# A change to a kernel

A Trainium2 kernel in raw Bass. Each change is traced through the code before it is run; then its result is given, and at the end why.

## The inputs

From the reference program:

~~~python
kernel_name = 'mk_adj_ffn_d1_adj_r2_2343b5'
~~~

The reference program's inputs, by name, type and shape:

~~~text
x: float32 [2048, 512]
adj: float32 [2048, 2048]
L0_gnn_W: float32 [8, 512, 64]
L0_gnn_a1: float32 [8, 64]
L0_gnn_a2: float32 [8, 64]
L0_gnn_W1: float32 [256, 512]
L0_gnn_b1: float32 [256]
L0_gnn_W2: float32 [128, 256]
L0_gnn_b2: float32 [128]
L0_gnn_W3: float32 [256, 128]
L0_gnn_b3: float32 [256]
L0_gnn_W4: float32 [512, 256]
L0_gnn_b4: float32 [512]
L0_ffn_gate_W: float32 [512, 8]
L0_ffn_gate_b: float32 [8]
L0_ffn_expert_W: float32 [8, 512, 512]
L0_ffn_expert_b: float32 [8, 512]
~~~

## The kernel

This version passes the check below. Parts that the changes do not touch are left out, as marked.

~~~python
from contextlib import ExitStack
import concourse.bass as bass
from concourse import mybir
ALU = mybir.AluOpType
ACT = mybir.ActivationFunctionType
AX = mybir.AxisListType
F32 = mybir.dt.float32
F32R = mybir.dt.float32r
BF16 = mybir.dt.bfloat16
RMAX = bass.bass_isa.ReduceOp.max
P = 128
N = 2048
F = 512
H = 8
D = 64
DX = D + 1
NT = N // P
KF = F // P
CH = 512
NC = N // CH
TC = CH // P
E = 8
# ... lines 23 to 32 left out
def layer_kernel(nc, x, adj_t, w, a1, a2, w1, b1, w2, b2, w3, b3, w4, b4,
                 gate_w, gate_b, expert_w, expert_b, ident, head_pick, before, out):
    with ExitStack() as whole:
        def sb(stack, name, shape, dt=F32):
            return stack.enter_context(nc.sbuf_tensor(name, shape, dt))
        def ps(stack, name, shape, dt=F32):
            return stack.enter_context(nc.psum_tensor(name, shape, dt))
        def sem(name):
            return whole.enter_context(nc.semaphore(name))
        carried = sem("carried")
        id_sb = sb(whole, "id_sb", [P, P])
        x_tiles = x.rearrange("(t p) f -> p t f", p=P)
        out_tiles = out.rearrange("(t p) f -> p t f", p=P)
        adj_tiles = adj_t.rearrange("(t p) i -> p t i", p=P)
        num = sb(whole, "num", [P, NT, H, DX])
        colsum = sb(whole, "colsum", [P, H, DX])
        attention = ExitStack()
        scale = sb(attention, "scale", [P, NT, H, 2])
        adj_bf = sb(attention, "adj_bf", [P, 2, NT, CH], BF16)
        steep_d = sb(attention, "steep_d", [P, NT, H])
        s_rows3 = sb(attention, "s_rows3", [96, N], BF16)
        pick = sb(attention, "pick", [96, H + 1, P], BF16)
        adj_in = sb(attention, "adj_in", [P, 2, CH])
        rows = adj_bf[0:2 * H, 1].rearrange("p t i -> p (t i)").bitcast(F32)[:, 0:N]
        with ExitStack() as st:
            xs = sb(st, "xs", [P, NT, F])
# ... lines 59 to 64 stand in the diff
            a_in = sb(st, "a_in", [P, 2, F])
            wa_prod = sb(st, "wa_prod", [P, KF, F])
            wa = sb(st, "wa", [P, KF, 2 * H])
            wa_hi = sb(st, "wa_hi", [P, KF, 2 * H], F32R)
            wa_lo = sb(st, "wa_lo", [P, KF, 2 * H], F32R)
            stats = sb(st, "stats", [P, TC, 6])
            mv = sb(st, "mv", [P, TC, 2])
            rstd = sb(st, "rstd", [P, TC])
            half = sb(st, "half", [P, TC])
            eps = sb(st, "eps", [P, TC])
            p_x = ps(st, "p_x", [P, KF, CH])
            p_wh = ps(st, "p_wh", [P, 2, F])
# ... lines 77 to 83 stand in the diff
            xt_done, xhi_done, xlo_done = sem("xt_done"), sem("xhi_done"), sem("xlo_done")
            wh_done, wh_out, rows_done, rows_out = sem("wh_done"), sem("wh_out"), sem("rows_done"), sem("rows_out")
            ones_done = sem("ones_done")
            with nc.Block() as block:
                @block.sync
                def _(sp):
                    for g in range(2):
                        sp.dma_start(xs[:, g * TC:(g + 1) * TC, :], x_tiles[:, g * TC:(g + 1) * TC, :]).then_inc(x_in[g], 16)
                    sp.dma_start(id_sb[:], ident).then_inc(id_in, 16)
                    sp.dma_start(w_raw[:], w.rearrange("(k p) c -> p k c", p=P)).then_inc(w_in, 16)
                    sp.dma_start(a_in[:, 0, :], a1.partition_broadcast(P)).then_inc(a_in_s, 16)
                    sp.dma_start(a_in[:, 1, :], a2.partition_broadcast(P)).then_inc(a_in_s, 16)
# ... lines 96 to 105 stand in the diff
                    pool.memset(eps[:], LN_EPS).then_inc(half_done, 1)
                    pool.memset(num[:, :, :, D:DX], 1.0).then_inc(ones_done, 1)
                    pool.memset(colsum[:, :, D:DX], float(N)).then_inc(ones_done, 1)
                    pool.wait_ge(half_done, 2)
                    def group(k):
                        pool.wait_ge(mean_done, TC * (k + 1))
                        pool.tensor_tensor(rstd[:], mv[:, :, 1], eps[:], ALU.add).then_inc(var_done, 1)
                        pool.wait_ge(var_done, k + 1)
                        pool.tensor_tensor(rstd[:], rstd[:], half[:], ALU.pow).then_inc(rstd_done, 1)
# ... lines 115 to 122 stand in the diff
                        k = gg * 2 + b
                        dve.wait_ge(x_in[b], 16 * (gg + 1))
                        dve.sem_inc(carried, 1)
                        for u in range(TC):
                            dve.bn_stats(stats[:, u, :], xs[:, bass.ds(k * TC + u, 1), :].rearrange("p a f -> p (a f)")).then_inc(wa_step, 1)
                        for u in range(TC):
                            dve.wait_ge(wa_step, k * TC + u + 5)
                            dve.sem_inc(carried, 1)
                            dve.bn_aggr(mv[:, u, :], stats[:, u, :]).then_inc(mean_done, 1)
                        dve.wait_ge(rstd_done, k + 1)
                        for u in range(TC):
                            xv = xs[:, bass.ds(k * TC + u, 1), :].rearrange("p a f -> p (a f)")
                            dve.tensor_scalar(xn[:, u, :], xv, mv[:, u, 0:1], rstd[:, u:u + 1], ALU.subtract, ALU.mult).then_inc(xn_done, 1)
                        for f in range(KF):
                            dve.wait_ge(xhi_done, k * KF + f + 1)
                            dve.tensor_tensor(xt_lo[:, b, f, :], p_x[:, f, :], xt_hi[:, b, f, :].bitcast(F32),
                                              ALU.subtract).then_inc(xlo_done, 1)
                    dve.wait_ge(w_in, 16)
                    dve.wait_ge(a_in_s, 32)
                    for i in range(2):
                        if i:
                            dve.wait_ge(wa_step, 2)
                        dve.tensor_tensor(wa_prod[:], w_raw[:], a_in[:, i:i + 1, :].broadcast_to([P, KF, F]),
                                          ALU.mult).then_inc(wa_step, 1)
                        dve.wait_ge(wa_step, 2 * i + 1)
                        dve.tensor_reduce(wa[:, :, i * H:(i + 1) * H], wa_prod[:].rearrange("p k (h d) -> p k h d", h=H),
                                          AX.X, ALU.add).then_inc(wa_step, 1)
# ... lines 150 to 177 left out
                def _(pe):
                    pe.wait_ge(id_in, 16)
                    def turn(k):
                        for u in range(TC):
                            pe.wait_ge(xn_done, k * TC + u + 1)
                            for f in range(KF):
                                mm = pe.transpose(p_x[:, f, u * P:(u + 1) * P],
                                                  xn[:, u, f * P:(f + 1) * P], id_sb[:])
                                if u == TC - 1:
                                    mm.then_inc(xt_done, 1)
                    def products(k, b, first):
# ... lines 189 to 191 left out
                        for n, (l, r) in enumerate([(wa_hi, xt_hi), (wa_hi, xt_lo), (wa_lo, xt_hi)]):
                            for f in range(KF):
                                mm = pe.matmul(p_rows[:], l[:, f, :], r[:, b, f, :], start=(n + f == 0), stop=(n == 2 and f == KF - 1))
                        mm.then_inc(rows_done, 1)
                        for u in range(TC):
                            if not (first and u < 2):
                                pe.wait_ge(wh_out, k * TC + u - 1)
                            for f in range(KF):
                                hi, lo = (t[:, b, f, u * P:(u + 1) * P] for t in (xt_hi, xt_lo))
                                pe.matmul(p_wh[:, u % 2, :], hi, w_hi[:, f, :], start=(f == 0), stop=False)
                                pe.matmul(p_wh[:, u % 2, :], hi, w_lo[:, f, :], start=False, stop=False)
                                mm = pe.matmul(p_wh[:, u % 2, :], lo, w_hi[:, f, :], start=False, stop=(f == KF - 1))
# ... lines 204 to 216 left out
        with ExitStack() as st:
# ... lines 218 to 237 left out
            with nc.Block() as block:
# ... lines 239 to 249 left out
                def _(pe):
                    for t in range(NT):
                        mm = pe.transpose(p_sd[:, t, :], rows[:, t * P:(t + 1) * P], id_sb[0:2 * H, 0:2 * H])
                    mm.then_inc(sd_done, 1)
                    pe.wait_ge(ones_s, 1)
                    for t in range(NT):
                        mm = pe.matmul(p_cs[:], ones[:], num[:, t, :, 0:D], start=(t == 0), stop=(t == NT - 1))
                    mm.then_inc(cs_done, 1)
                @block.vector
                def _(dve):
# ... lines 260 to 277 left out
                    with dve.Fori(0, NT) as t:
                        for s in range(2):
                            dve.wait_ge(cut1, 2 * t + s + 1)
                            dve.wait_ge(cut3, 2 * t + s + 1)
                            first = uv[:, bass.ds(t, 1), :, s, 0, :].rearrange("p a h d -> p (a h) d")
# ... lines 283 to 298 left out
                def _(pool):
# ... lines 300 to 302 left out
                    with pool.Fori(0, NT) as t:
                        for s in range(2):
                            pool.wait_ge(rest1, 2 * t + s + 1)
                            pool.tensor_tensor(wgt[:, 0, s], num[:, bass.ds(t, 1), :, :].rearrange("p a h d -> p (a h) d"),
                                               ex[:, s, bass.ds(t, 1), :].rearrange("p a h -> p (a h)").unsqueeze(2).broadcast_to([P, H, DX]),
                                               ALU.mult).then_inc(wgt_done, 1)
                @block.scalar
                def _(act):
                    act.wait_ge(zero_s, 1)
                    act.activation(s_rows3[0:H, :], rows[0:H, :], ACT.Copy).then_inc(p1_s, 1)
# ... lines 313 to 318 left out
                    with act.Fori(0, NT) as t:
                        for s in range(2):
                            act.wait_ge(wgt_done, 2 * t + s + 1)
                            act.activation(uv[:, bass.ds(t, 1), :, s, 0, :].rearrange("p a h d -> p (a h) d"),
                                           wgt[:, 0, s], ACT.Copy).then_inc(cut1, 1)
                        for s in range(2):
                            act.wait_ge(rest1, 2 * t + s + 3)
                            act.activation(uv[:, bass.ds(t, 1), :, s, 1, :].rearrange("p a h d -> p (a h) d"),
                                           wgt[:, 1, s], ACT.Copy).then_inc(cut2, 1)
                    act.wait_ge(pick_s, 16)
                    act.activation(pick[:], pick_in[:].rearrange("p (h c) -> p h c", h=H), ACT.Copy).then_inc(pickb_s, 1)
                    act.wait_ge(rest_s, 2)
                    act.activation(s_rows3[32:32 + H, :], part2[:], ACT.Copy).then_inc(p2_s, 1)
        RB = 2
        HT = NG * TC
        with ExitStack() as st:
            m1 = sb(st, "m1", [P, NG, JG, CH], BF16)
# ... lines 336 to 341 stand in the diff
            s_ready, relu_done, m1_ready, m1_used, m0_ready = (
                sem("s_ready"), sem("relu_done"), sem("m1_ready"), sem("m1_used"), sem("m0_ready"))
            tiles_done, acc_read, sums_used, scaled, fill_s = (
                sem("tiles_done"), sem("acc_read"), sem("sums_used"), sem("scaled"), sem("fill_s"))
            DXX = 2 * PARTS * DX
            def heads(eng, body):
                with eng.Fori(0, NC // 2) as cc:
                    for cb in range(2):
                        with eng.Fori(0, H // 2) as hh:
                            for hb in range(2):
                                body((cc * 2 + cb) * H + hh * 2 + hb, cc * 2 + cb, hh * 2 + hb, hb, cb)
            with nc.Block() as block:
                @block.sync
                def _(sp):
                    for c in range(1, NC):
                        with sp.Fori(0, NT // 2) as j:
                            sp.wait_ge(conv_done, (c - 1) * (NT // 2) + 1 + j)
                            sp.dma_start(adj_in[:], adj_tiles[:, bass.ds(j * 2, 2), c * CH:(c + 1) * CH]).then_inc(adj_in_s, 16)
                @block.gpsimd
                def _(pool):
                    pool.sem_inc(conv_done, 1)
                    pool.sem_inc(sums_used, 3)
                    def scale_head(n, c, h, hb):
                        pool.wait_ge(acc_read, TC * n + 2 * TC)
# ... lines 366 to 374 stand in the diff
                        for h in range(H):
                            if c < NC - 1:
                                pool.wait_ge(adj_in_s, (c * H + 1 + h) * 16)
                                pool.tensor_scalar(adj_bf[:, (c + 1) % 2, h * 2:(h + 1) * 2, :], adj_in[:], 0.0, None,
                                                   ALU.is_gt).then_inc(conv_done, 1)
                            scale_head(h + c * H, c, h, h % 2)
                @block.scalar
                def _(act):
                    act.sem_inc(relu_done, 2 * NG * JG)
                    def body(n, c, h, hb, cb):
                        act.wait_ge(s_ready, n + 1)
                        for g in range(NG):
                            act.wait_ge(m1_used, n * NG + g + 1)
                            act.wait_ge(m0_ready, n * NG + g + 1)
                            for j in range(JG):
                                t = g * JG + j
                                act.activation(m1[:, g, j, :], p_s[:, hb, :], ACT.Relu, scale=STEEP,
                                               bias=steep_d[:, t, bass.ds(h, 1)]).then_inc(relu_done, 1)
                    heads(act, body)
                @block.vector
                def _(dve):
                    dve.sem_inc(m0_ready, NG)
                    dve.memset(fill[:], 0.0).then_inc(fill_s, 1)
                    def evacuate(n, hb):
                        dve.wait_ge(sums_used, n + 1)
# ... lines 400 to 417 left out
                def _(pe):
# ... lines 419 to 423 left out
                    pe.matmul(p_s[:, 0, :], pick[:, 0, :], s_rows3[:, 0:CH], start=True, stop=True).then_inc(s_ready, 1)
                    def body(n, c, h, hb, cb):
                        for g in range(NG):
                            if g == 1:
                                pe.wait_ge(relu_done, n * NG * JG + 2 * NG * JG)
                                pe.matmul(p_s[:, 1 - hb, :], pick[:, bass.ds(h + 1, 1), :].rearrange("p a c -> p (a c)"),
                                          s_rows3[:, bass.ds(c * CH, CH)], start=True, stop=True).then_inc(s_ready, 1)
                            pe.wait_ge(m1_ready, n * NG + g + 1)
                            for i in range(TC):
                                if g == 0:
                                    pe.wait_ge(acc_read, n * TC + i + 1)
                                for j in range(JG):
                                    mm = pe.matmul(p_acc[:, i, 0:DXX // 2], m1[:, g, j, i * P:(i + 1) * P],
                                                   uv[:, g * JG + j, bass.ds(h, 1), 0].rearrange("p a k d -> p (a k d)"),
                                                   start=(g == 0 and j == 0), stop=False, skip_group_check=True)
                            mm.then_inc(m1_used, 1)
                            pe.wait_ge(m0_ready, n * NG + g + 1 + NG)
                            for i in range(TC):
                                for j in range(JG):
                                    mm = pe.matmul(p_acc[:, i, DXX // 2:DXX], m0[:, g % RB, j, i * P:(i + 1) * P],
                                                   uv[:, g * JG + j, bass.ds(h, 1), 1].rearrange("p a k d -> p (a k d)"),
                                                   start=False, stop=(g == NG - 1 and j == JG - 1), skip_group_check=True)
                                mm.then_inc(tiles_done, 1)
                    heads(pe, body)
        attention.close()
        late = ExitStack()
# ... lines 450 to 456 stand in the diff
            for name, src, k, m_ in layers:
                cut[name] = (sb(st, name + "_hi", [P, k // P, m_], F32R), sb(st, name + "_lo", [P, k // P, m_], F32R))
            b1_sb, b2_sb, b3_sb = sb(st, "b1_sb", [P, F1 // P]), sb(st, "b2_sb", [P, F2 // P]), sb(st, "b3_sb", [P, F3 // P])
            b4_sb = sb(st, "b4_sb", [P, F])
            h_sb = sb(st, "h_sb", [P, TC, F])
            e_sb = sb(st, "e_sb", [P, TC, F])
            et_hi = sb(st, "et_hi", [P, KF, CH], F32R)
            et_lo = sb(st, "et_lo", [P, KF, CH], F32R)
# ... lines 465 to 472 stand in the diff
            rstd = sb(st, "rstd2", [P, TC])
            half = sb(st, "half2", [P, TC])
# ... lines 475 to 502 stand in the diff
                    for i, (name, src, k, m_) in enumerate(layers):
                        sp.dma_start(raw[name], src.rearrange("(k p) m -> p k m", p=P)).then_inc(raw_in[i], 16)
# ... lines 505 to 643 stand in the diff
            ew_lo = sb(st, "ew_lo", [P, 2, KF, F], F32R)
# ... lines 645 to 663 stand in the diff
                @block.sync
                def _(sp):
                    for dst, src in ((gb_sb[:], gate_b.partition_broadcast(P)), (tri[:], before.partition_broadcast(P)), (eb_sb[:], expert_b)):
                        sp.dma_start(dst, src).then_inc(small_in, 16)
                    ew = expert_w.rearrange("e (k p) f -> e p k f", p=P)
                    with sp.Fori(0, E // 2) as ee:
                        for b in range(2):
                            sp.wait_ge(ewlo_s, ee * 2 + b + 1)
                            sp.dma_start(raw_w[:, b], ew[bass.ds(ee * 2 + b, 1)].rearrange("e p k f -> p (e k) f")).then_inc(ew_in[b], 16)
                    for t in range(NT):
                        sp.wait_ge(y_read, RING + (E) * NT + t + 1)
                        sp.dma_start(out_tiles[:, t, :], x2[:, t, :]).then_inc(out_s, 16)
                    sp.wait_ge(out_s, 16 * NT)
                @block.gpsimd
                def _(pool):
                    pool.sem_inc(ewlo_s, 2)
                    with pool.Fori(0, E // 2) as ee:
                        for b in range(2):
                            pool.wait_ge(ewhi_s, ee * 2 + b + 1)
                            pool.tensor_tensor(ew_lo[:, b], raw_w[:, b], ew_hi[:, b].bitcast(F32), ALU.subtract).then_inc(ewlo_s, 1)
                @block.scalar
                def _(act):
                    def cut_hi(ee, b):
                        act.wait_ge(ew_in[b], 16 * (ee + 1))
                        act.wait_ge(y_done, ee * 2 * NT + b * NT + 2 * NT)
                        act.activation(ew_hi[:, b], raw_w[:, b], ACT.Copy).then_inc(ewhi_s, 1)
                    act.sem_inc(y_done, 3 * NT)
                    for b in range(2):
                        cut_hi(0, b)
                    act.wait_ge(sc_step, 7)
                    act.activation(pr[:], pr[:], ACT.Exp).then_inc(ex2_s, 1)
                    with act.Fori(1, E // 2) as ee:
                        for b in range(2):
                            cut_hi(ee, b)
                @block.vector
                def _(dve):
                    steps = [0]
                    def step(ins):
                        steps[0] += 1
# ... lines 703 to 710 stand in the diff
                    step(dve.tensor_tensor(gt[:], other, own, ALU.is_gt))
                    step(dve.tensor_tensor(eq[:], other, own, ALU.is_equal))
                    ones_before = tri[:].rearrange("p (e f) -> p e f", e=E).unsqueeze(1).broadcast_to([P, NT, E, E])
                    step(dve.tensor_tensor(eq[:], eq[:], ones_before, ALU.mult))
                    step(dve.tensor_reduce(col[:, 0, :], sc[:], AX.X, ALU.max))
                    step(dve.tensor_tensor(pr[:], sc[:], col[:, 0, :].unsqueeze(2).broadcast_to([P, NT, E]), ALU.subtract))
                    step(dve.tensor_tensor(gt[:], gt[:], eq[:], ALU.add))
                    step(dve.tensor_reduce(rank[:], gt[:], AX.X, ALU.add))
                    step(dve.tensor_scalar(rank[:], rank[:], float(TOPK), None, ALU.is_lt))
                    dve.wait_ge(ex2_s, 1)
                    step(dve.tensor_reduce(col[:, 1, :], pr[:], AX.X, ALU.add))
                    step(dve.reciprocal(col[:, 1, :], col[:, 1, :]))
                    step(dve.tensor_tensor(pr[:], pr[:], col[:, 1, :].unsqueeze(2).broadcast_to([P, NT, E]), ALU.mult))
                    step(dve.scalar_tensor_tensor(pr[:], pr[:], W_THRES, rank[:], ALU.max, ALU.mult))
                    step(dve.tensor_reduce(col[:, 2, :], pr[:], AX.X, ALU.add))
                    step(dve.tensor_scalar(col[:, 2, :], col[:, 2, :], float(TOPK), None, ALU.mult))
                    step(dve.reciprocal(col[:, 3, :], col[:, 2, :]))
                    step(dve.tensor_tensor(pr[:], pr[:], col[:, 3, :].unsqueeze(2).broadcast_to([P, NT, E]), ALU.mult))
                    def expert(e, first):
                        for t in range(NT):
                            dve.wait_ge(y_done, e * NT + t + 1 + 3 * NT)
                            if not first:
                                dve.wait_ge(y_read, (e - 1) * NT + t + 1 + RING)
                            dve.scalar_tensor_tensor(x2[:, t, :], p_y[:, t % RING, :], pr[:, t, bass.ds(e, 1)], x2[:, t, :],
                                                     ALU.mult, ALU.add).then_inc(y_read, 1)
                    dve.sem_inc(y_read, RING)
                    expert(0, True)
                    for t4 in range(NC):
                        dve.wait_ge(ct_done, t4 + 1)
                        dve.tensor_copy(comb_t[:, t4 * CH:(t4 + 1) * CH], p_c[:, t4 % 3, :]).then_inc(ct_out, 1)
                    with dve.Fori(1, E) as e:
                        expert(e, False)
                    for t in range(NT):
                        dve.wait_ge(y_done, E * NT + t + 1 + 3 * NT)
                        dve.wait_ge(y_read, (E - 1) * NT + t + 1 + RING)
# ... lines 746 to 754 stand in the diff
                            pe.wait_ge(y_read, e * NT + t + 1)
                            for f in range(KF):
                                hi, lo = x2t_hi[:, f, t * P:(t + 1) * P], x2t_lo[:, f, t * P:(t + 1) * P]
                                pe.matmul(p_y[:, t % RING, :], hi, ew_hi[:, b, f, :], start=(f == 0), stop=False)
                                pe.matmul(p_y[:, t % RING, :], hi, ew_lo[:, b, f, :], start=False, stop=False)
                                mm = pe.matmul(p_y[:, t % RING, :], lo, ew_hi[:, b, f, :], start=False, stop=(f == KF - 1))
                            mm.then_inc(y_done, 1)
                    expert(0, 0)
                    pe.wait_ge(sc_step, 18)
                    for t in range(NT):
                        if t == 3 * TC:
                            pe.wait_ge(ct_out, 1)
                        mm = pe.transpose(p_c[:, t // TC % 3, t % TC * P:(t % TC + 1) * P], pr[:, t, :], id_sb[:])
                        if t % TC == TC - 1:
                            mm.then_inc(ct_done, 1)
                    expert(1, 1)
                    with pe.Fori(1, E // 2) as ee:
                        for b in range(2):
                            expert(ee * 2 + b, b)
                    pe.wait_ge(ct_out, NC)
                    for t in range(NT):
                        pe.wait_ge(y_read, E * NT + t + 1)
                        pe.matmul(p_y[:, t % RING, :], comb_t[:, t * P:(t + 1) * P], eb_sb[:], start=True, stop=True).then_inc(y_done, 1)
# ... lines 778 to 813 left out
~~~

## The check

Each version is built for the chip and then run in the instruction-level simulator with its race detector on. The run must end, and the outputs must be finite and agree with the reference within bounds. A version can fail by a data race, a semaphore race, a deadlock, NaN or inf, wrong values, a read of memory that it has not written, or a refusal by the build. The simulator fills memory that was never written with NaN and refuses most reads of bytes that still belong to an earlier tile.

## Change 1, to the kernel above

~~~diff
--- before.py
+++ after.py
@@ -59,6 +59,7 @@
             xt_hi = sb(st, "xt_hi", [P, 2, KF, CH], F32R)
             xt_lo = sb(st, "xt_lo", [P, 2, KF, CH], F32R)
             xn = sb(st, "xn", [P, TC, F])
+            adj_in2 = sb(st, "adj_in2", [P, 2, CH])
             w_raw = sb(st, "w_raw", [P, KF, F])
             w_hi = sb(st, "w_hi", [P, KF, F], F32R)
             w_lo = sb(st, "w_lo", [P, KF, F], F32R)
@@ -77,7 +78,7 @@
             p_rows = ps(st, "p_rows", [2 * H, CH])
             id_in, w_in, a_in_s = sem("id_in"), sem("w_in"), sem("a_in_s")
             x_in = [sem("x_in0"), sem("x_in1")]
-            a0_in, a0_read = sem("a0_in"), sem("a0_read")
+            a0_in, a0_read = [sem("a0_in0"), sem("a0_in1")], sem("a0_read")
             whi_done, wlo_done, wa_step, wa_cut = sem("whi_done"), sem("wlo_done"), sem("wa_step"), sem("wa_cut")
             half_done, var_done, mean_done, rstd_done, xn_done = (
                 sem("half_done"), sem("var_done"), sem("mean_done"), sem("rstd_done"), sem("xn_done"))
@@ -96,10 +97,10 @@
                     for g in range(2, NC):
                         sp.wait_ge(x_in[g % 2], 16)
                         sp.dma_start(xs[:, g * TC:(g + 1) * TC, :], x_tiles[:, g * TC:(g + 1) * TC, :]).then_inc(x_in[g % 2], 16)
-                    sp.dma_start(adj_in[:], adj_tiles[:, 0:2, 0:CH]).then_inc(a0_in, 16)
-                    with sp.Fori(1, NT // 2) as j:
-                        sp.wait_ge(a0_read, j)
-                        sp.dma_start(adj_in[:], adj_tiles[:, bass.ds(j * 2, 2), 0:CH]).then_inc(a0_in, 16)
+                    for j in range(NT // 2):
+                        if j >= 2:
+                            sp.wait_ge(a0_read, j - 1)
+                        sp.dma_start((adj_in, adj_in2)[j % 2][:], adj_tiles[:, j * 2:(j + 1) * 2, 0:CH]).then_inc(a0_in[j % 2], 16)
                 @block.gpsimd
                 def _(pool):
                     pool.memset(half[:], -0.5).then_inc(half_done, 1)
@@ -115,8 +116,8 @@
                     with pool.Fori(0, NC) as k:
                         group(k)
                     for j in range(NT // 2):
-                        pool.wait_ge(a0_in, 16 * (j + 1))
-                        pool.tensor_scalar(adj_bf[:, 0, j * 2:(j + 1) * 2, :], adj_in[:], 0.0, None, ALU.is_gt).then_inc(a0_read, 1)
+                        pool.wait_ge(a0_in[j % 2], 16 * (j // 2 + 1))
+                        pool.tensor_scalar(adj_bf[:, 0, j * 2:(j + 1) * 2, :], (adj_in, adj_in2)[j % 2][:], 0.0, None, ALU.is_gt).then_inc(a0_read, 1)
                 @block.vector
                 def _(dve):
                     def group(gg, b):
@@ -336,6 +337,8 @@
             m0 = sb(st, "m0", [P, RB, JG, CH], BF16)
             sums = sb(st, "sums", [P, 2, TC, 2, DX])
             fill = sb(st, "fill", [P, CH], BF16)
+            empty = sb(st, "empty", [P, TC])
+            mean = sb(st, "mean", [P, TC, DX])
             p_acc = ps(st, "p_acc", [P, TC, CH])
             p_s = ps(st, "p_s", [P, 2, CH])
             adj_in_s, conv_done = sem("adj_in_s"), sem("conv_done")
@@ -366,9 +369,16 @@
                         pool.tensor_tensor(sums[:, hb], sums[:, hb],
                                            scale[:, c * TC:(c + 1) * TC, h, :].unsqueeze(3).broadcast_to([P, TC, 2, DX]),
                                            ALU.mult).then_inc(scaled, 1)
-                        pool.wait_ge(scaled, n + 1)
-                        pool.tensor_tensor(num[:, c * TC:(c + 1) * TC, h, :],
-                                           sums[:, hb, :, 0, :], sums[:, hb, :, 1, :], ALU.add).then_inc(sums_used, 1)
+                        mine = num[:, c * TC:(c + 1) * TC, h, :]
+                        pool.wait_ge(scaled, 4 * n + 1)
+                        pool.tensor_tensor(mine, sums[:, hb, :, 0, :], sums[:, hb, :, 1, :], ALU.add).then_inc(sums_used, 1)
+                        pool.wait_ge(sums_used, n + 4)
+                        pool.tensor_scalar(empty[:], num[:, c * TC:(c + 1) * TC, h, D], 0.0, None, ALU.is_equal).then_inc(scaled, 1)
+                        pool.wait_ge(scaled, 4 * n + 2)
+                        pool.tensor_tensor(mean[:], colsum[:, h:h + 1, :].broadcast_to([P, TC, DX]),
+                                           empty[:].unsqueeze(2).broadcast_to([P, TC, DX]), ALU.mult).then_inc(scaled, 1)
+                        pool.wait_ge(scaled, 4 * n + 3)
+                        pool.tensor_tensor(mine, mine, mean[:], ALU.add).then_inc(scaled, 1)
                     for c in range(NC):
                         if c >= 1 and c < NC - 1:
                             pool.wait_ge(m0_ready, c * H * NG + NG)
@@ -450,7 +460,7 @@
         x2 = sb(late, "x2", [P, NT, F])
         x2t_hi = sb(late, "x2t_hi", [P, KF, N], F32R)
         x2t_lo = sb(late, "x2t_lo", [P, KF, N], F32R)
-        g_rows = sb(late, "g_rows", [E, N])
+        sc = sb(late, "sc", [P, NT, E])
         with ExitStack() as st:
             layers = [("w1", w1, F, F1), ("w2", w2, F1, F2), ("w3", w3, F2, F3), ("w4", w4, F3, F), ("gate", gate_w, F, E)]
             cut = {}
@@ -465,8 +475,6 @@
             y_f = sb(st, "y_f", [P, 2, CH])
             y_hi = sb(st, "y_hi", [P, 2, CH], F32R)
             y_lo = sb(st, "y_lo", [P, 2, CH], F32R)
-            empty = sb(st, "empty", [P, NT, H])
-            add = sb(st, "add", [P, TC, DX])
             rden = sb(st, "rden", [P, TC, H])
             stats = sb(st, "stats2", [P, TC, 6])
             mv = sb(st, "mv2", [P, TC, 2])
@@ -475,28 +483,27 @@
             eps = sb(st, "eps2", [P, TC])
             p_t = ps(st, "p_t", [P, KF, CH])
             p_m = ps(st, "p_m", [P, 4, CH])
-            empty_s = sem("empty_s")
             raw_in = [sem(f"raw_in{i}") for i in range(5)]
             b_in, raw_hi, raw_lo = sem("b_in"), sem("raw_hi"), sem("raw_lo")
-            xb_in, half_s, e_step, fixed, h_step, exp_s = (
-                sem("xb_in"), sem("half_s"), sem("e_step"), sem("fixed"), sem("h_step"), sem("exp_s"))
+            xb_in, half_s, h_step, exp_s = sem("xb_in"), sem("half_s"), sem("h_step"), sem("exp_s")
             turned, e_hi, e_lo = sem("turned"), sem("e_hi"), sem("e_lo")
             mm_done, y_act, y_cut = sem("mm_done"), sem("y_act"), sem("y_cut")
             xb_s, x2_s, stat_s, mean_s, var_s, rstd_s = (
                 sem("xb_s"), sem("x2_s"), sem("stat_s"), sem("mean_s"), sem("var_s"), sem("rstd_s"))
             xn2_s, turned2, n_hi, n_lo, g_done, g_out = (
                 sem("xn2_s"), sem("turned2"), sem("n_hi"), sem("n_lo"), sem("g_done"), sem("g_out"))
-            off = 0
-            raw = {}
-            flat = e_sb[:].rearrange("p t f -> p (t f)")
-            flat2 = h_sb[:].rearrange("p t f -> p (t f)")
+            raw, at = {}, 0
+            flat = x2[:].rearrange("p t f -> p (t f)")
             for name, src, k, m_ in layers:
-                size = k // P * m_
-                home, at = (flat, off) if off + size <= TC * F else (flat2, 0)
-                raw[name] = home[:, at:at + size].rearrange("p (k m) -> p k m", m=m_)
-                off = off + size if home is flat else off
-                if home is flat2:
-                    flat2 = flat2[:, size:]
+                raw[name] = flat[:, at:at + k // P * m_].rearrange("p (k m) -> p k m", m=m_)
+                at += k // P * m_
+            def spare(c):
+                return num[:, c * TC:(c + 1) * TC].rearrange("p t h d -> p (t h d)")[:, 0:TC * F].rearrange("p (t f) -> p t f", f=F)
+            def steps(stage_parts):
+                for k in range(NC + 2):
+                    for lag, part in stage_parts:
+                        if 0 <= k - lag < NC:
+                            part(k - lag)
             with nc.Block() as block:
                 @block.sync
                 def _(sp):
@@ -505,139 +512,167 @@
                     for dst, src in ((b1_sb, b1), (b2_sb, b2), (b3_sb, b3)):
                         sp.dma_start(dst[:], src).then_inc(b_in, 16)
                     sp.dma_start(b4_sb[:], b4.partition_broadcast(P)).then_inc(b_in, 16)
-                    with sp.Fori(0, NC) as c:
-                        sp.wait_ge(h_step, c * 5 + 5)
-                        sp.dma_start(e_sb[:], x_tiles[:, bass.ds(c * TC, TC), :]).then_inc(xb_in, 16)
+                    for c in range(NC):
+                        sp.wait_ge(h_step, c * 5 + 2)
+                        sp.dma_start(spare(c), x_tiles[:, c * TC:(c + 1) * TC, :]).then_inc(xb_in, 16)
                 @block.gpsimd
                 def _(pool):
                     pool.memset(half[:], -0.5).then_inc(half_s, 1)
                     pool.memset(eps[:], LN_EPS).then_inc(half_s, 1)
                     pool.wait_ge(b_in, 64)
                     pool.wait_ge(half_s, 2)
-                    pool.wait_ge(empty_s, 1)
-                    with pool.Fori(0, NC) as c:
-                        for h in range(H):
-                            part = num[:, bass.ds(c * TC, TC), h, :]
-                            pool.tensor_tensor(add[:], colsum[:, h:h + 1, :].broadcast_to([P, TC, DX]),
-                                               empty[:, bass.ds(c * TC, TC), h:h + 1].broadcast_to([P, TC, DX]), ALU.mult).then_inc(e_step, 1)
-                            pool.wait_ge(e_step, c * 2 * H + 2 * h + 1)
-                            pool.tensor_tensor(part, part, add[:], ALU.add).then_inc(e_step, 1)
-                            pool.wait_ge(e_step, c * 2 * H + 2 * h + 2)
+                    def residual(c):
                         pool.wait_ge(xb_in, 16 * (c + 1))
-                        pool.tensor_tensor(e_sb[:], e_sb[:], b4_sb[:].unsqueeze(1).broadcast_to([P, TC, F]), ALU.add).then_inc(xb_s, 1)
+                        pool.tensor_tensor(spare(c), spare(c), b4_sb[:].unsqueeze(1).broadcast_to([P, TC, F]), ALU.add).then_inc(xb_s, 1)
+                    def deviation(c):
                         pool.wait_ge(mean_s, TC * (c + 1))
                         pool.tensor_tensor(rstd[:], mv[:, :, 1], eps[:], ALU.add).then_inc(var_s, 1)
                         pool.wait_ge(var_s, c + 1)
                         pool.tensor_tensor(rstd[:], rstd[:], half[:], ALU.pow).then_inc(rstd_s, 1)
+                    steps([(0, residual), (1, deviation)])
                 @block.vector
                 def _(dve):
                     for i, (name, src, k, m_) in enumerate(layers):
                         dve.wait_ge(raw_hi, i + 1)
                         dve.tensor_tensor(cut[name][1][:], raw[name], cut[name][0][:].bitcast(F32), ALU.subtract).then_inc(raw_lo, 1)
-                    dve.tensor_scalar(empty[:], num[:, :, :, D], 0.0, None, ALU.is_equal).then_inc(empty_s, 1)
-                    dve.wait_ge(raw_lo, len(layers))
-                    with dve.Fori(0, NC) as c:
-                        dve.wait_ge(e_step, (c + 1) * 2 * H)
-                        dve.reciprocal(rden[:], num[:, bass.ds(c * TC, TC), :, D]).then_inc(h_step, 1)
+                    def heads_out(c):
+                        mine = num[:, c * TC:(c + 1) * TC]
+                        dve.reciprocal(rden[:], mine[:, :, :, D]).then_inc(h_step, 1)
                         dve.wait_ge(h_step, c * 5 + 1)
-                        heads_out = h_sb[:].rearrange("p t (h d) -> p t h d", h=H)
-                        dve.tensor_tensor(heads_out, num[:, bass.ds(c * TC, TC), :, 0:D],
+                        if c:
+                            dve.wait_ge(turned, c * KF)
+                        dve.tensor_tensor(h_sb[:].rearrange("p t (h d) -> p t h d", h=H), mine[:, :, :, 0:D],
                                           rden[:].unsqueeze(3).broadcast_to([P, TC, H, D]), ALU.mult).then_inc(h_step, 1)
                         dve.wait_ge(h_step, c * 5 + 2)
                         dve.tensor_scalar(e_sb[:], h_sb[:], 0.0, None, ALU.min).then_inc(h_step, 1)
+                    def elu(c):
                         dve.wait_ge(exp_s, c + 1)
                         dve.scalar_tensor_tensor(h_sb[:], h_sb[:], 0.0, e_sb[:], ALU.max, ALU.add).then_inc(h_step, 1)
                         dve.wait_ge(h_step, c * 5 + 4)
                         dve.tensor_scalar(h_sb[:], h_sb[:], -1.0, None, ALU.add).then_inc(h_step, 1)
+                    def enc_lo(c):
                         for f in range(KF):
                             dve.wait_ge(e_hi, c * KF + f + 1)
                             dve.tensor_tensor(et_lo[:, f, :], p_t[:, f, :], et_hi[:, f, :].bitcast(F32), ALU.subtract).then_inc(e_lo, 1)
-                        for n, slot in enumerate((0, 1, 0, 0, 1)):
+                    def hidden_lo(c, first, slots):
+                        for n, slot in enumerate(slots, first):
                             dve.wait_ge(y_act, c * 10 + 2 * n + 2)
                             dve.tensor_tensor(y_lo[:, slot, :], y_f[:, slot, :], y_hi[:, slot, :].bitcast(F32), ALU.subtract).then_inc(y_cut, 1)
+                    def layer_out(c):
                         dve.wait_ge(xb_s, c + 1)
                         for i in range(TC):
                             dve.wait_ge(mm_done, c * 9 + 6 + i)
-                            dve.tensor_tensor(x2[:, bass.ds(c * TC + i, 1), :].rearrange("p a f -> p (a f)"),
-                                              p_m[:, (1 + i) % 4, :], e_sb[:, i, :], ALU.add).then_inc(x2_s, 1)
+                            dve.tensor_tensor(x2[:, c * TC + i, :], p_m[:, (2 + i) % 4, :], spare(c)[:, i, :], ALU.add).then_inc(x2_s, 1)
                         for i in range(TC):
                             dve.wait_ge(x2_s, c * TC + i + 1)
-                            dve.sem_inc(carried, 1)
-                            dve.bn_stats(stats[:, i, :], x2[:, bass.ds(c * TC + i, 1), :].rearrange("p a f -> p (a f)")).then_inc(stat_s, 1)
+                            dve.bn_stats(stats[:, i, :], x2[:, c * TC + i, :]).then_inc(stat_s, 1)
                         for i in range(TC):
                             dve.wait_ge(stat_s, c * TC + i + 1)
-                            dve.sem_inc(carried, 1)
                             dve.bn_aggr(mv[:, i, :], stats[:, i, :]).then_inc(mean_s, 1)
+                    def norm(c):
                         dve.wait_ge(rstd_s, c + 1)
                         for i in range(TC):
-                            dve.tensor_scalar(h_sb[:, i, :], x2[:, bass.ds(c * TC + i, 1), :].rearrange("p a f -> p (a f)"),
-                                              mv[:, i, 0:1], rstd[:, i:i + 1], ALU.subtract, ALU.mult).then_inc(xn2_s, 1)
+                            dve.tensor_scalar(spare(c)[:, i, :], x2[:, c * TC + i, :], mv[:, i, 0:1], rstd[:, i:i + 1],
+                                              ALU.subtract, ALU.mult).then_inc(xn2_s, 1)
+                    def norm_lo(c):
                         for f in range(KF):
                             dve.wait_ge(n_hi, c * KF + f + 1)
-                            here = (slice(None), f, bass.ds(c * CH, CH))
+                            here = (slice(None), f, slice(c * CH, (c + 1) * CH))
                             dve.tensor_tensor(x2t_lo[here], p_t[:, f, :], x2t_hi[here].bitcast(F32), ALU.subtract).then_inc(n_lo, 1)
+                    steps([(2, norm), (0, heads_out), (1, lambda c: hidden_lo(c, 0, (0, 1))), (2, norm_lo),
+                           (1, lambda c: hidden_lo(c, 2, (0,))), (0, elu), (1, lambda c: hidden_lo(c, 3, (0, 1))),
+                           (0, enc_lo), (1, layer_out)])
                 @block.scalar
                 def _(act):
                     for i, (name, src, k, m_) in enumerate(layers):
                         act.wait_ge(raw_in[i], 16)
                         act.activation(cut[name][0][:], raw[name], ACT.Copy).then_inc(raw_hi, 1)
                     act.wait_ge(b_in, 64)
-                    with act.Fori(0, NC) as c:
+                    def exp(c):
                         act.wait_ge(h_step, c * 5 + 3)
                         act.activation(e_sb[:], e_sb[:], ACT.Exp).then_inc(exp_s, 1)
+                    def enc_hi(c):
                         for f in range(KF):
                             act.wait_ge(turned, c * KF + f + 1)
                             act.activation(et_hi[:, f, :], p_t[:, f, :], ACT.Copy).then_inc(e_hi, 1)
-                        for n, (bank, bias, slot) in enumerate([(0, b1_sb[:, 0:1], 0), (1, b1_sb[:, 1:2], 1), (2, b2_sb[:, 0:1], 0),
-                                                                (3, b3_sb[:, 0:1], 0), (0, b3_sb[:, 1:2], 1)]):
+                    hidden = [(0, b1_sb[:, 0:1], 0), (1, b1_sb[:, 1:2], 1), (2, b2_sb[:, 0:1], 0),
+                              (0, b3_sb[:, 0:1], 0), (1, b3_sb[:, 1:2], 1)]
+                    def relu(c, which):
+                        for n in which:
+                            bank, bias, slot = hidden[n]
                             act.wait_ge(mm_done, c * 9 + (5 if n == 3 else n + 1))
                             act.activation(y_f[:, slot, :], p_m[:, bank, :], ACT.Relu, bias=bias).then_inc(y_act, 1)
                             act.activation(y_hi[:, slot, :], p_m[:, bank, :], ACT.Relu, bias=bias).then_inc(y_act, 1)
+                    def norm_hi(c):
                         for f in range(KF):
                             act.wait_ge(turned2, c * KF + f + 1)
-                            act.activation(x2t_hi[:, f, bass.ds(c * CH, CH)], p_t[:, f, :], ACT.Copy).then_inc(n_hi, 1)
+                            act.activation(x2t_hi[:, f, c * CH:(c + 1) * CH], p_t[:, f, :], ACT.Copy).then_inc(n_hi, 1)
+                    def scores(c):
                         act.wait_ge(g_done, c + 1)
-                        act.activation(g_rows[:, bass.ds(c * CH, CH)], p_m[0:E, 1, :], ACT.Copy).then_inc(g_out, 1)
+                        act.activation(sc[:, c * TC:(c + 1) * TC, :], p_m[:, 3, 0:TC * E].rearrange("p (t e) -> p t e", e=E),
+                                       ACT.Copy).then_inc(g_out, 1)
+                    steps([(0, exp), (1, lambda c: relu(c, (0, 1))), (2, norm_hi), (1, lambda c: relu(c, (2,))),
+                           (2, scores), (1, lambda c: relu(c, (3, 4))), (0, enc_hi)])
                 @block.tensor
                 def _(pe):
                     pe.wait_ge(raw_lo, len(layers))
-                    pe.sem_inc(g_out, 1)
-                    def product(dst, name, o, k, hi, lo, m_=P):
+                    def product(dst, name, o, k, hi, lo):
                         w_h, w_l = cut[name]
                         for n, (l, r) in enumerate([(w_h, hi), (w_l, hi), (w_h, lo)]):
                             for f in range(k):
-                                mm = pe.matmul(dst, l[:, f, o * P:o * P + m_], r(f), start=(n + f == 0), stop=(n == 2 and f == k - 1))
+                                mm = pe.matmul(dst, l[:, f, o * P:(o + 1) * P], r[:, f, :], start=(n + f == 0), stop=(n == 2 and f == k - 1))
                         return mm
-                    with pe.Fori(0, NC) as c:
-                        def turn(done):
-                            for f in range(KF):
-                                for i in range(TC):
-                                    mm = pe.transpose(p_t[:, f, i * P:(i + 1) * P], h_sb[:, i, f * P:(f + 1) * P], id_sb[:])
-                                mm.then_inc(done, 1)
+                    def turn(src, done):
+                        for f in range(KF):
+                            for i in range(TC):
+                                mm = pe.transpose(p_t[:, f, i * P:(i + 1) * P], src[:, i, f * P:(f + 1) * P], id_sb[:])
+                            mm.then_inc(done, 1)
+                    def turn_enc(c):
                         pe.wait_ge(h_step, c * 5 + 5)
-                        turn(turned)
+                        if c >= 2:
+                            pe.wait_ge(n_lo, (c - 1) * KF)
+                        turn(h_sb, turned)
+                    def layer1(c):
                         pe.wait_ge(e_lo, (c + 1) * KF)
-                        pe.wait_ge(g_out, c + 1)
+                        if c:
+                            pe.wait_ge(x2_s, c * TC)
                         for o in range(F1 // P):
-                            product(p_m[:, o, :], "w1", o, KF, lambda f: et_hi[:, f, :], lambda f: et_lo[:, f, :]).then_inc(mm_done, 1)
+                            product(p_m[:, o, :], "w1", o, KF, et_hi, et_lo).then_inc(mm_done, 1)
+                    def layer2(c):
                         pe.wait_ge(y_cut, c * 5 + 2)
-                        product(p_m[:, 2, :], "w2", 0, 2, lambda f: y_hi[:, f, :], lambda f: y_lo[:, f, :]).then_inc(mm_done, 1)
+                        product(p_m[:, 2, :], "w2", 0, 2, y_hi, y_lo).then_inc(mm_done, 1)
+                    def layer3(c):
                         pe.wait_ge(y_cut, c * 5 + 3)
                         for o in range(F3 // P):
-                            product(p_m[:, (3 + o) % 4, :], "w3", o, 1, lambda f: y_hi[:, f, :], lambda f: y_lo[:, f, :]).then_inc(mm_done, 1)
+                            product(p_m[:, o, :], "w3", o, 1, y_hi, y_lo).then_inc(mm_done, 1)
+                    def layer4(c):
                         pe.wait_ge(y_cut, c * 5 + 5)
+                        if c:
+                            pe.wait_ge(g_out, c - 1) if c >= 2 else None
                         w_h, w_l = cut["w4"]
                         for i in range(TC):
-                            dst = p_m[:, (1 + i) % 4, :]
                             for n, (l, r) in enumerate([(y_hi, w_h), (y_hi, w_l), (y_lo, w_h)]):
                                 for f in range(2):
-                                    mm = pe.matmul(dst, l[:, f, i * P:(i + 1) * P], r[:, f, :], start=(n + f == 0), stop=(n == 2 and f == 1))
+                                    mm = pe.matmul(p_m[:, (2 + i) % 4, :], l[:, f, i * P:(i + 1) * P], r[:, f, :],
+                                                   start=(n + f == 0), stop=(n == 2 and f == 1))
                             mm.then_inc(mm_done, 1)
+                    def turn_norm(c):
                         pe.wait_ge(xn2_s, (c + 1) * TC)
-                        turn(turned2)
+                        if c + 1 < NC:
+                            pe.wait_ge(e_lo, (c + 2) * KF)
+                        turn(spare(c), turned2)
+                    def gate(c):
                         pe.wait_ge(n_lo, (c + 1) * KF)
-                        at = bass.ds(c * CH, CH)
-                        product(p_m[0:E, 1, :], "gate", 0, KF, lambda f: x2t_hi[:, f, at], lambda f: x2t_lo[:, f, at], E).then_inc(g_done, 1)
+                        pe.wait_ge(x2_s, min(c + 2, NC) * TC if c + 2 > NC - 1 else (c + 1) * TC)
+                        w_h, w_l = cut["gate"]
+                        for i in range(TC):
+                            at = slice((c * TC + i) * P, (c * TC + i + 1) * P)
+                            for n, (l, r) in enumerate([(x2t_hi, w_h), (x2t_hi, w_l), (x2t_lo, w_h)]):
+                                for f in range(KF):
+                                    mm = pe.matmul(p_m[:, 3, i * E:(i + 1) * E], l[:, f, at], r[:, f, :],
+                                                   start=(n + f == 0), stop=(n == 2 and f == KF - 1))
+                        mm.then_inc(g_done, 1)
+                    steps([(1, layer1), (2, turn_norm), (1, layer2), (2, gate), (1, layer3), (0, turn_enc), (1, layer4)])
         with ExitStack() as st:
             raw_w = sb(st, "raw_w", [P, 2, KF, F])
             ew_hi = sb(st, "ew_hi", [P, 2, KF, F], F32R)
@@ -645,19 +680,17 @@
             gb_sb = sb(st, "gb_sb", [P, E])
             tri = sb(st, "tri", [P, E * E])
             eb_sb = sb(st, "eb_sb", [E, F])
-            sc = sb(st, "sc", [P, NT, E])
             gt = sb(st, "gt", [P, NT, E, E])
             eq = sb(st, "eq", [P, NT, E, E])
             rank = sb(st, "rank", [P, NT, E])
             col = sb(st, "col", [P, 4, NT])
             pr = sb(st, "pr", [P, NT, E])
-            comb_t = g_rows
+            comb_t = num[:].rearrange("p t h d -> p (t h d)")[0:E, 0:N]
             p_y = ps(st, "p_y", [P, 4, F])
-            p_g = ps(st, "p_g", [P, NT * E])
             p_c = ps(st, "p_c", [E, 3, CH])
             ew_in = [sem("ew_in0"), sem("ew_in1")]
-            small_in, ewhi_s, ewlo_s, gt_s, sc_step, ex2_s = (
-                sem("small_in"), sem("ewhi_s"), sem("ewlo_s"), sem("gt_s"), sem("sc_step"), sem("ex2_s"))
+            small_in, ewhi_s, ewlo_s, sc_step, ex2_s = (
+                sem("small_in"), sem("ewhi_s"), sem("ewlo_s"), sem("sc_step"), sem("ex2_s"))
             ct_done, ct_out, y_done, y_read, out_s = sem("ct_done"), sem("ct_out"), sem("y_done"), sem("y_read"), sem("out_s")
             RING = 4
             with nc.Block() as block:
@@ -703,8 +736,7 @@
                         ins.then_inc(sc_step, 1)
                         dve.wait_ge(sc_step, steps[0])
                     dve.wait_ge(small_in, 48)
-                    dve.wait_ge(gt_s, 1)
-                    step(dve.tensor_tensor(sc[:], p_g[:].rearrange("p (t e) -> p t e", e=E), gb_sb[:].unsqueeze(1).broadcast_to([P, NT, E]), ALU.add))
+                    step(dve.tensor_tensor(sc[:], sc[:], gb_sb[:].unsqueeze(1).broadcast_to([P, NT, E]), ALU.add))
                     step(dve.tensor_scalar(sc[:], sc[:], GATE_EPS, None, ALU.max))
                     other = sc[:].unsqueeze(2).broadcast_to([P, NT, E, E])
                     own = sc[:].unsqueeze(3).broadcast_to([P, NT, E, E])
@@ -746,9 +778,6 @@
                         dve.tensor_tensor(x2[:, t, :], p_y[:, t % RING, :], x2[:, t, :], ALU.add).then_inc(y_read, 1)
                 @block.tensor
                 def _(pe):
-                    for t in range(NT):
-                        mm = pe.transpose(p_g[:, t * E:(t + 1) * E], g_rows[:, t * P:(t + 1) * P], id_sb[0:E, 0:E])
-                    mm.then_inc(gt_s, 1)
                     def expert(e, b):
                         pe.wait_ge(ewlo_s, e + 3)
                         for t in range(NT):
~~~

### Trace

1. The diff, in order.
- Block 1: `adj_in2` added (4096 B per partition). `a0_in` becomes two semaphores. The sync loads of adjacency alternate two buffers, and the pool conversion follows them.
- Attention block: `empty` and `mean` are added. `scale_head` gains three pool instructions on `scaled`, `sums_used`, `num` and `colsum`.
- Late: `g_rows` is replaced by `sc`. The raw weights move into `x2`, and `spare(c)` aliases `num`.
- The dense block becomes a skewed schedule, `steps`, on four engines. It touches `p_t`, banks 0 to 3 of `p_m`, and `h_step`, `xb_in`, `x2_s`, `g_out`, `n_lo`, `e_lo`.
- Last block: the `p_g` transpose and `gt_s` go, and `comb_t` aliases `num`.

2. Block 1 space in bytes. The outer and attention buffers are 512+33280+2080+1024+32768+512+4096+2304+4096 = 80672. The inner ones are 32768+16384+16384+8192+4096+3·8192+4096+8192+768+176 = 115632. The total is 196304. The Trainium skill's SBUF page gives about 208 KiB usable, 212992, so it fits.

3. Can DMA j overwrite a buffer still being read? For j=2 the wait is `a0_read` 1, so conversion 0 is done. For j=7 it is 6, so conversions 0 to 5 are done, and buffer 1 was last read by 5. On `a0_in[0]`, j=2 is issued only after conversion 0 waited for 16, so each semaphore has one load in flight. Closed by `sp.wait_ge(a0_read, j - 1)`.

4. `scale_head`. `scaled` gets 4 increments per head: scaling, `empty`, `mean`, final add. For n=0 the waits are 1, 2, 3; for n=1 they are 5, 6, 7; for n=31 they are 125, 126, 127. `sums_used` starts at 3, so head n's add brings n+4, which is awaited before `empty` reads `num`. Does `mean` of head n+1 overwrite data the add of head n still reads? The wait for 4(n+1)+1 = 4n+5 includes that add's increment 4n+4. Closed. All operands are in SBUF, legal for the pool engine.

5. Late space. Outer buffers 35872, late 32768·3+512 = 98816, together 134688. With F1=256, F2=128, F3=256 the cut weights take 20736. Biases are 20+2048, `h_sb`, `e_sb`, `et_hi`, `et_lo` 32768, the y buffers 12288, small ones 304. The total is 202852, below the limit. The removal of `g_rows` pays for `sc`.

6. Raw weights take 1024+256+256+1024+32 = 2592 elements of `x2`. The first write into them is `layer_out(0)`, after `mm_done`, which follows `pe.wait_ge(raw_lo, len(layers))`. Both readers are finished by then.

7. `spare(c)`: 4·8·65 = 2080 elements, of which 2048 are used. The load waits for `h_step` 5c+2, which is the product that last reads that part of `num`. The memory is safe. The semaphore is another question: does load 1 start only after load 0 has landed? Load 0 starts at `h_step` 2, load 1 at 7. Between them the vector queue runs min, `elu(0)`, `enc_lo(0)` and `heads_out(1)`, none of which waits on `xb_in` or `xb_s`. The pool waits for `xb_in` 16 in `residual(0)`, but nothing carries that wait back to sync before load 1. The Trainium skill's DMA page warns that two DMAs in flight on one semaphore can together fill a partial count. This is a possible semaphore race. In time, load 0 has the whole ELU, transpose and cut chain to land before load 1 starts.

8. Tensor queue with NC=4, `steps` running k=0 to 5.
k=0: `turn_enc(0)`.
k=1: `layer1(0)`, `layer2(0)`, `layer3(0)`, `turn_enc(1)`, `layer4(0)`.
k=2: `layer1(1)`, `turn_norm(0)`, `layer2(1)`, `gate(0)`, `layer3(1)`, `turn_enc(2)`, `layer4(1)`.
k=4: `layer1(3)`, `turn_norm(2)`, `layer2(3)`, `gate(2)`, `layer3(3)`, `layer4(3)`.

9. `p_t` sharing. `turn_norm(0)` waits for `e_lo` 8, so `enc_lo(1)` has read the banks. `turn_enc(2)` waits for `n_lo` 4, so `norm_lo(0)` has. Closed.

10. Bank 3: may `layer4(1)` overwrite scores of `gate(0)` unread? The explicit `g_out` wait is absent at c=1 and one short at c=2. However `layer4(1)` waits for `y_cut` 10, which needs `y_act` 20 from `relu(1, (3, 4))`. That stands behind `scores(0)` on the scalar queue, which the skill calls strict FIFO. Closed by `pe.wait_ge(y_cut, c * 5 + 5)`.

11. `gate(c)` against the vector engine's read of bank 3. The line is `pe.wait_ge(x2_s, min(c + 2, NC) * TC if c + 2 > NC - 1 else (c + 1) * TC)`.
c=0: 2 > 3 is false, so 4; `layer_out(0)` ran at k=1. Met.
c=1: 3 > 3 is false, so 8; `layer_out(1)` is at vector k=2. Met.
c=2: 4 > 3 is true, so min(4,4)·4 = 16.
Only `layer_out` increments `x2_s`, 4 per chunk, so 16 needs all of `layer_out(3)`. Its first add waits for `mm_done` 3·9+6 = 33. Before `gate(2)` the tensor queue has issued 27 for chunks 0 to 2, then 2 from `layer1(3)` and 1 from `layer2(3)`: 30. Numbers 31 and 32 come from `layer3(3)`, and 33 from `layer4(3)`, both behind `gate(2)` in the k=4 list.

12. Could another engine supply the missing increments? `x2_s` stands at 12, and no `sem_inc` on `x2_s` or `mm_done` is printed in this block, which the diff and the kernel listing together show whole. The tensor queue waits for 16 and the vector queue cannot reach `layer_out(3)`. The cycle does not depend on timing.

13. Last block: `sc` is written whole by four `scores` calls of 4 tiles, and [128,16,8] plus broadcast `gb_sb` is legal. `comb_t` needs 2048 of 8320 elements, after `num` is dead. Removed `gt_s` has its wait removed too.

14. Two faults stand. The shared `xb_in` is an ordering hazard that could be reported earlier, as a semaphore race, if the detector treats the loads as unordered. The wait of `gate(2)` for `x2_s` 16 is unsatisfiable on every schedule, so it ranks first. The forecast is a hang at k=4.

Verdict before the run: it deadlocks (chance of passing: 3 in 100).

### Result

The version failed with a semaphore race.

~~~text
SemaphoreRace: SP (I-3970) increments semaphore 169:xb_in from 16 to 32 and is not ordered after Pool (I-3982)'s wait for it >= 16, which can be met by SP (I-3968) (incremented it to 16) and also by this update: on hardware the wait may pass after either.
~~~

## Trying a fix

Step 7 found this: `xb_in` going from 16 to 32 is load 1, unordered after load 0 and Pool's `residual(0)` wait for 16. Sync must await earlier loads. Step 11's impossible wait for 16 in `gate(2)` and step 10's short `g_out` count need mending too.

~~~diff
--- before.py
+++ after.py
@@ -514,4 +514,6 @@
                     sp.dma_start(b4_sb[:], b4.partition_broadcast(P)).then_inc(b_in, 16)
                     for c in range(NC):
+                        if c:
+                            sp.wait_ge(xb_in, 16 * c)
                         sp.wait_ge(h_step, c * 5 + 2)
                         sp.dma_start(spare(c), x_tiles[:, c * TC:(c + 1) * TC, :]).then_inc(xb_in, 16)
@@ -649,5 +651,5 @@
                         pe.wait_ge(y_cut, c * 5 + 5)
                         if c:
-                            pe.wait_ge(g_out, c - 1) if c >= 2 else None
+                            pe.wait_ge(g_out, c)
                         w_h, w_l = cut["w4"]
                         for i in range(TC):
@@ -664,5 +666,5 @@
                     def gate(c):
                         pe.wait_ge(n_lo, (c + 1) * KF)
-                        pe.wait_ge(x2_s, min(c + 2, NC) * TC if c + 2 > NC - 1 else (c + 1) * TC)
+                        pe.wait_ge(x2_s, (c + 1) * TC)
                         w_h, w_l = cut["gate"]
                         for i in range(TC):
~~~

Each load now follows the increments that every earlier Pool wait counts. `gate(2)` needs 12, which `layer_out(2)` supplies at k=3, and 12 still covers the last reads of bank 3. `layer4(c)` waits for `scores(c - 1)`, whose `gate(c - 1)` stands earlier in the tensor queue, so no new cycle appears. No space or semaphore is added. The remaining risk is a fault in code that the first report hid. Chance of passing: 85 in 100.

The patched version passed the check.

The run confirms that the three edits together pass in the simulator; no chip ran them. The `sp.wait_ge(xb_in, 16 * c)` edit cures the race. It gives up overlap between loads of `spare(c)`. A direct wait by sync for `xb_in`, as "Sync must await earlier loads" was carried out, is not the only cure: a wait by sync for `xb_s` of `c` would put load `c` after Pool's previous wait, which is the other safe order (not run). The text before the diff says that "step 10's short `g_out` count" needs mending, but step 10 had rightly closed it with the `y_cut` wait, so that edit only states the order directly. No run tested an edit alone.

## Why change 1 failed

An increment that a `>=` wait did not count, but by which that wait can also be met, must be ordered after that wait or after the increments it counted. The original had the first: each load's `h_step` followed `e_step` of its chunk, which Pool raised only after its previous `xb_in` wait. A second chain gave the same order: the vector queue waited for `xb_s` of the previous chunk, which Pool raises after its `xb_in` wait, before it raised the `h_step` of the next chunk. The change removed `e_step`, and `steps` put `heads_out(c + 1)` ahead of `layer_out(c)`, which holds that `xb_s` wait, so both chains were lost. On a chip `residual(0)` could read unlanded bytes, by the page that step 7 cites.

The trace in hindsight. Step 14 went wrong. Step 7 had found this race, but step 14 put it below the hang because the hang is certain on every schedule. The detector judges ordering, not landing times, so the remark in step 7 that load 0 has time to land carried no weight. The printed order settles which comes first: load 1 needs only `heads_out(1)` in k=1, while `gate(2)` is issued in k=4.

The hang of steps 11 and 12 recounts correctly as a second fault, though no run showed it. The patched version asks `gate(2)` for `x2_s` 12 in place of 16. Even that is implied by the line before it: `pe.wait_ge(n_lo, (c + 1) * KF)` needs `norm_lo(c)`, which follows `layer_out(c)` on the vector queue.

To carry over. When a change moves increments of one semaphore or removes waits that ordered them, trace a chain of waits from each wait for a count, or from the increments it counts, to every increment that it does not count. If both chains are missing for DMA increments of one semaphore, as here, expect the race report before a hang that lies later in the program.
